# Prologue reordering across the scalar, vector and tensor engines: demodulation squares and roots, the style-to-scale chain, one LoRA add, and the warm-up matmuls

A Trainium2 kernel in raw Bass, reviewed for correctness before it was run.

## The reference

~~~python
import numpy as np
import jax
import jax.numpy as jnp
def _softmax(x, axis=-1):
    return jax.nn.softmax(x, axis=axis)
def _gelu(x):
    return jax.nn.gelu(x, approximate=True)
def _silu(x):
    return jax.nn.silu(x)
def _sigmoid(x):
    return jax.nn.sigmoid(x)
def _layernorm(x, axis=-1, eps=1e-05):
    m = jnp.mean(x, axis=axis, keepdims=True)
    v = jnp.var(x, axis=axis, keepdims=True)
    return (x - m) / jnp.sqrt(v + eps)
def _scatter_add(tgt, idx, src, axis=0):
    return tgt.at[idx].add(src)
def _segment_sum(src, seg, n):
    return jax.ops.segment_sum(src, seg, n)
kernel_name = 'mk_adaln_ffn_d1_seqx_r8_67c5cd'
def setup_inputs(seed: int=0):
    np.random.seed(seed)
    _w = jnp.asarray
    def _rec_inputs():
        import jax
        import jax.numpy as jnp
        _rk = jax.random.key(seed)
        x = -0.0003929 + 0.9999 * jax.random.normal(jax.random.fold_in(_rk, 1), (64, 32, 512), jnp.float32)
        _lenS = 32 - jax.random.randint(jax.random.fold_in(_rk, 7), (64,), 0, max(1, 32 // 4) + 1, jnp.int32)
        _lenS2 = 32 - jax.random.randint(jax.random.fold_in(_rk, 8), (64,), 0, max(1, 32 // 4) + 1, jnp.int32)
        cond_512 = 0.00782532 + 1.00527 * jax.random.normal(jax.random.fold_in(_rk, 11), (64, 64), jnp.float32)
        return (x, cond_512)
    x, cond_512 = _rec_inputs()
    def _L0_cond_setup():
        import jax, jax.numpy as jnp
        from jax import lax
        import numpy as np
        CIN, COUT, K, STYLE_DIM = (32, 32, 3, 64)
        N_LAYERS = 4
        TYPES = ('same', 'upsample', 'same', 'downsample')
        SCALE = 1.0 / float(np.sqrt(CIN * K ** 2))
        EPS = 1e-08
        _BK = np.array([1.0, 3.0, 3.0, 1.0], dtype=np.float32)
        BLUR_K = _BK / _BK.sum()
        def _blur(x, kern, pad):
            B, C, _ = x.shape
            xp = jnp.pad(x, ((0, 0), (0, 0), (pad[0], pad[1])))
            w = jnp.broadcast_to(kern.astype(x.dtype)[None, None, :], (C, 1, kern.shape[0]))
            return lax.conv_general_dilated(xp, w, (1,), 'VALID', feature_group_count=C, dimension_numbers=('NCH', 'OIH', 'NCH'))
        def _conv_same(x, w):
            p = (K - 1) // 2
            return lax.conv_general_dilated(x[None], w, (1,), [(p, p)], dimension_numbers=('NCH', 'OIH', 'NCH'))[0]
        def _conv_down(x, w):
            return lax.conv_general_dilated(x[None], w, (2,), 'VALID', dimension_numbers=('NCH', 'OIH', 'NCH'))[0]
        def _conv_up(x, w_t):
            return lax.conv_transpose(x[None], w_t, (2,), 'VALID', dimension_numbers=('NCH', 'IOH', 'NCH'), transpose_kernel=True)[0]
        def _layer(x, style, w, b, mw, mb, typ):
            s = style @ mw.T + mb
            weight = SCALE * w * s[:, None, :, None]
            demod = lax.rsqrt(jnp.sum(weight * weight, axis=(2, 3)) + EPS)
            weight = weight * demod[:, :, None, None]
            blur_k = jnp.asarray(BLUR_K)
            if typ == 'same':
                out = jax.vmap(_conv_same)(x, weight) + b[None, :, None]
            elif typ == 'upsample':
                out = jax.vmap(_conv_up)(x, weight.transpose(0, 2, 1, 3)) + b[None, :, None]
                out = _blur(out, 2.0 * blur_k, (1, 1))
            elif typ == 'downsample':
                xb = _blur(x, blur_k, (2, 2))
                out = jax.vmap(_conv_down)(xb, weight) + b[None, :, None]
            else:
                raise NotImplementedError(typ)
            return out
        key = jax.random.key(seed)
        ks = jax.random.split(key, 6)
        B, L = (16, 512)
        return {'x': jax.random.normal(ks[0], (B, CIN, L), dtype=jnp.float32), 'style': jax.random.normal(ks[1], (B, STYLE_DIM), dtype=jnp.float32), 'weights': jax.random.normal(ks[2], (N_LAYERS, COUT, CIN, K), dtype=jnp.float32), 'biases': jax.random.normal(ks[3], (N_LAYERS, COUT), dtype=jnp.float32) * 0.1, 'mod_w': jax.random.normal(ks[4], (N_LAYERS, CIN, STYLE_DIM), dtype=jnp.float32) / np.sqrt(STYLE_DIM), 'mod_b': 1.0 + 0.1 * jax.random.normal(ks[5], (N_LAYERS, CIN), dtype=jnp.float32)}
    _L0_cond_all = _L0_cond_setup()
    _L0_cond_in = {k: v for k, v in _L0_cond_all.items() if k in ('weights', 'biases', 'mod_w', 'mod_b')}
    del _L0_cond_all
    def _L0_ffn_setup():
        import jax, jax.numpy as jnp
        import numpy as np
        B_, S, D_IN, D_OUT = (4, 256, 512, 512)
        N, RANK, ALPHA = (8, 16, 32)
        SCALE = ALPHA / RANK
        key = jax.random.key(seed)
        kx, ka, kb, kw, kbias = jax.random.split(key, 5)
        x = jax.random.normal(kx, (B_, S, D_IN), dtype=jnp.float32)
        lora_A = jax.random.normal(ka, (N, RANK, D_IN), dtype=jnp.float32) * (1.0 / np.sqrt(D_IN))
        lora_B = jax.random.normal(kb, (N, D_OUT, RANK), dtype=jnp.float32) * (1.0 / np.sqrt(RANK))
        W = jax.random.normal(kw, (D_OUT, D_IN), dtype=jnp.float32) * (1.0 / np.sqrt(D_IN))
        bias = jax.random.normal(kbias, (D_OUT,), dtype=jnp.float32) * 0.01
        lora_weights = jnp.full((N,), 1.0 / N, dtype=jnp.float32)
        return {'x': x, 'lora_A': lora_A, 'lora_B': lora_B, 'W': W, 'bias': bias, 'lora_weights': lora_weights}
    _L0_ffn_all = _L0_ffn_setup()
    _L0_ffn_in = {k: v for k, v in _L0_ffn_all.items() if k in ('lora_A', 'lora_B', 'W', 'bias', 'lora_weights')}
    del _L0_ffn_all
    return {'x': x, 'cond_512': cond_512, 'L0_cond_weights': _L0_cond_in['weights'], 'L0_cond_biases': _L0_cond_in['biases'], 'L0_cond_mod_w': _L0_cond_in['mod_w'], 'L0_cond_mod_b': _L0_cond_in['mod_b'], 'L0_ffn_lora_A': _L0_ffn_in['lora_A'], 'L0_ffn_lora_B': _L0_ffn_in['lora_B'], 'L0_ffn_W': _L0_ffn_in['W'], 'L0_ffn_bias': _L0_ffn_in['bias'], 'L0_ffn_lora_weights': _L0_ffn_in['lora_weights']}
def reference(x, cond_512, L0_cond_weights, L0_cond_biases, L0_cond_mod_w, L0_cond_mod_b, L0_ffn_lora_A, L0_ffn_lora_B, L0_ffn_W, L0_ffn_bias, L0_ffn_lora_weights):
    import jax
    import jax.numpy as jnp
    def _L0_cond_ref(x, style, weights, biases, mod_w, mod_b):
        import jax, jax.numpy as jnp
        from jax import lax
        import numpy as np
        CIN, COUT, K, STYLE_DIM = (32, 32, 3, 64)
        N_LAYERS = 4
        TYPES = ('same', 'upsample', 'same', 'downsample')
        SCALE = 1.0 / float(np.sqrt(CIN * K ** 2))
        EPS = 1e-08
        _BK = np.array([1.0, 3.0, 3.0, 1.0], dtype=np.float32)
        BLUR_K = _BK / _BK.sum()
        def _blur(x, kern, pad):
            B, C, _ = x.shape
            xp = jnp.pad(x, ((0, 0), (0, 0), (pad[0], pad[1])))
            w = jnp.broadcast_to(kern.astype(x.dtype)[None, None, :], (C, 1, kern.shape[0]))
            return lax.conv_general_dilated(xp, w, (1,), 'VALID', feature_group_count=C, dimension_numbers=('NCH', 'OIH', 'NCH'))
        def _conv_same(x, w):
            p = (K - 1) // 2
            return lax.conv_general_dilated(x[None], w, (1,), [(p, p)], dimension_numbers=('NCH', 'OIH', 'NCH'))[0]
        def _conv_down(x, w):
            return lax.conv_general_dilated(x[None], w, (2,), 'VALID', dimension_numbers=('NCH', 'OIH', 'NCH'))[0]
        def _conv_up(x, w_t):
            return lax.conv_transpose(x[None], w_t, (2,), 'VALID', dimension_numbers=('NCH', 'IOH', 'NCH'), transpose_kernel=True)[0]
        def _layer(x, style, w, b, mw, mb, typ):
            s = style @ mw.T + mb
            weight = SCALE * w * s[:, None, :, None]
            demod = lax.rsqrt(jnp.sum(weight * weight, axis=(2, 3)) + EPS)
            weight = weight * demod[:, :, None, None]
            blur_k = jnp.asarray(BLUR_K)
            if typ == 'same':
                out = jax.vmap(_conv_same)(x, weight) + b[None, :, None]
            elif typ == 'upsample':
                out = jax.vmap(_conv_up)(x, weight.transpose(0, 2, 1, 3)) + b[None, :, None]
                out = _blur(out, 2.0 * blur_k, (1, 1))
            elif typ == 'downsample':
                xb = _blur(x, blur_k, (2, 2))
                out = jax.vmap(_conv_down)(xb, weight) + b[None, :, None]
            else:
                raise NotImplementedError(typ)
            return out
        out = x
        for i, typ in enumerate(TYPES):
            out = _layer(out, style, weights[i], biases[i], mod_w[i], mod_b[i], typ)
        return out
    def _L0_ffn_ref(x, lora_A, lora_B, W, bias, lora_weights):
        import jax, jax.numpy as jnp
        import numpy as np
        B_, S, D_IN, D_OUT = (4, 256, 512, 512)
        N, RANK, ALPHA = (8, 16, 32)
        SCALE = ALPHA / RANK
        h = jnp.einsum('bsd,nrd->nbsr', x, lora_A)
        coef = (SCALE * lora_weights)[:, None, None]
        lora_out = jnp.einsum('nbsr,nor->bso', h, lora_B * coef)
        base = jnp.einsum('bsd,od->bso', x, W) + bias
        return base + lora_out
    x = x + _L0_ffn_ref(_L0_cond_ref(x, cond_512, L0_cond_weights, L0_cond_biases, L0_cond_mod_w, L0_cond_mod_b), L0_ffn_lora_A, L0_ffn_lora_B, L0_ffn_W, L0_ffn_bias, L0_ffn_lora_weights)
    return x
_drawn_inputs = setup_inputs
def setup_inputs(seed=0):
    import zlib
    import numpy as np
    out = dict(_drawn_inputs(seed))
    spreads = {'L0_ffn_lora_weights': (0.125, 0.2)}
    factors = {'L0_ffn_bias': 7.827}
    for name, (base, spread) in spreads.items():
        noise = np.random.default_rng([zlib.crc32(name.encode()), seed]).standard_normal(out[name].shape)
        drawn = base * np.exp(spread * noise) if base else spread * noise
        out[name] = jnp.asarray(drawn.astype(out[name].dtype))
    for name, factor in factors.items():
        out[name] = (out[name] * factor).astype(out[name].dtype)
    return out
~~~

## The kernel before

This version passed the check below.

Parts that the change does not touch are left out, as marked.

~~~python
from contextlib import ExitStack
import numpy as np
import concourse.bass as bass
from concourse import mybir
F32 = mybir.dt.float32
F32R = mybir.dt.float32r
ALU = mybir.AluOpType
ACT = mybir.ActivationFunctionType
B, C, L = 64, 32, 512
LAYERS, K, STYLE = 4, 3, 64
RANKS = 128
P = 128
POS = P // C
J = L // POS
OCT = 8
QUAD = 4
NOCT = B // OCT
HALVES = OCT // QUAD
TAPS = 6
SCALE = 1.0 / float(np.sqrt(C * K ** 2))
LORA_SCALE = 32 / 16
EPS = 1e-8
SPLIT = [(1, 0), (0, 1), (0, 0)]
BLUR = [1 / 8, 3 / 8, 3 / 8, 1 / 8]
W0T, W2T, W1F, W0F, W1T, W2F, W3F = range(7)
def build(nc, wpack, style, cols, lora_a, lora_b, wt, bias, x_blocks, x_edges, x_rows, out):
    ctx = ExitStack()
    with ctx:
        def sb(name, shape, dtype=F32):
            return ctx.enter_context(nc.sbuf_tensor(name, shape, dtype))
        def pair(name, shape):
            return [sb(f"{name}_hi", shape, F32R), sb(f"{name}_lo", shape, F32R)]
        def pb(name, shape):
            return ctx.enter_context(nc.psum_tensor(name, shape, F32))
        def sem(name):
            return ctx.enter_context(nc.semaphore(name))
        w_sb = sb("w_sb", [P, 7, K * C])
        style_sb = sb("style_sb", [STYLE, LAYERS * P + B])
        cols_sb = sb("cols_sb", [P, 9])
# ... lines 40 to 54 left out
        s1t_pair = pair("s1t_pair", [P, 10 * C])
        s0f = sb("s0f", [P, 12 * C])
        s2f = sb("s2f", [P, 12 * C])
        s1f = sb("s1f", [P, 16 * C])
# ... lines 59 to 61 left out
        sty2 = sb("sty2", [P, LAYERS, B])
        root = sb("root", [P, LAYERS, B])
        root01 = sb("root01", [P, B])
        dem1 = sb("dem1", [P, B])
        dem2 = sb("dem2", [P, B])
        dem3 = sb("dem3", [P, B])
        eps_col = sb("eps_col", [P, 1])
        act_warm = sb("act_warm", [P, 1])
        wsq = sb("wsq", [C, LAYERS, K, POS, C])
        sc_t = sb("sc_t", [P, B])
        sc_v = sb("sc_v", [P, B])
        sc_y0 = sb("sc_y0", [P, B])
        bs_y0 = sb("bs_y0", [P, B])
        bs_v = sb("bs_v", [P, B])
        bs_t = sb("bs_t", [P, B])
        bs_end = sb("bs_end", [P, B])
        out_scale = sb("out_scale", [P, B // QUAD])
        out_const = sb("out_const", [P, B // QUAD])
        const_rep = sb("const_rep", [P, B])
        full_t = sb("full_t", [P, 2, OCT, C])
        full_v = sb("full_v", [P, 2, OCT, C])
        full_y0 = sb("full_y0", [P, 2, OCT, C])
        a_t = pair("a_t", [P, 2, OCT, C])
        a_v = pair("a_v", [P, 2, OCT, C])
        a_y0 = pair("a_y0", [P, 2, OCT, C])
        taps = sb("taps", [P, 3, POS, OCT, C])
        e_x = sb("e_x", [P, 4, B])
        e_y0 = sb("e_y0", [P, 7, B])
        e_v = sb("e_v", [P, 8, B])
        e_t = sb("e_t", [P, 8, B])
        e_const = sb("e_const", [P, B])
        e_diff = sb("e_diff", [P, 2, B])
        e_out = sb("e_out", [P, 2, P], F32R)
        ident = sb("ident", [P, P])
        y_half = [sb(f"y_half{h}", [P, 2, POS, QUAD, C], F32R) for h in range(HALVES)]
        w_pair = pair("w_pair", [P, POS, L])
        r_half = [sb(f"r_half{h}", [P, L]) for h in range(HALVES)]
        o_half = [sb(f"o_half{h}", [P, L]) for h in range(HALVES)]
        coef = sb("coef", [P, 1])
        lora_bc = sb("lora_bc", [P, L])
        w_part = sb("w_part", [P, 2, L])
        w_fold = sb("w_fold", [P, L])
        w_total = sb("w_total", [P, L])
        warm = sb("warm", [P, L], F32R)
        ones = sb("ones", [P, P])
        ps_y = [pb(f"ps_y{h}", [P, L]) for h in range(HALVES)]
        ps_z = [pb(f"ps_z{h}", [P, L]) for h in range(HALVES)]
        ps_av = pb("ps_av", [P, L])
        ps_ay0 = pb("ps_ay0", [P, L])
        ps_h = pb("ps_h", [P, L])
        ps_h4 = pb("ps_h4", [P, L])
        LORA_BANK = [ps_h, ps_h4, ps_y[1], ps_y[0]]
        e_dram = nc.dram_tensor("edge_rows", [2, 2 * POS, B, C], F32, kind="Internal").ap()
        ld_style = sem("ld_style")
        ld_cols = sem("ld_cols")
        ld_w = sem("ld_w")
        ld_xe = sem("ld_xe")
        ld_wt = sem("ld_wt")
        ld_lora_a = sem("ld_lora_a")
        ld_lora_b = sem("ld_lora_b")
        ld_bias = sem("ld_bias")
        ld_x = [sem(f"ld_x{h}") for h in range(HALVES)]
        ld_r = [sem(f"ld_r{h}") for h in range(HALVES)]
        zeroed = sem("zeroed")
        warm_ready = sem("warm_ready")
        taps_zeroed = sem("taps_zeroed")
        ident_zero = sem("ident_zero")
        ident_ready = sem("ident_ready")
        strip_t = sem("strip_t")
        strip_s1t = sem("strip_s1t")
        split_high = sem("split_high")
        split_low = sem("split_low")
        strip_f = sem("strip_f")
        ve = sem("ve")
        coef_ready = sem("coef_ready")
        sty_ready = sem("sty_ready")
        demod_in = sem("demod_in")
        squared = sem("squared")
        blur3_ready = sem("blur3_ready")
        w3_ready = sem("w3_ready")
        blur1_step = sem("blur1_step")
        blur1r_ready = sem("blur1r_ready")
        sty_mm = sem("sty_mm")
        dem_mm = sem("dem_mm")
        rooted = sem("rooted")
        lora_mm = sem("lora_mm")
        lora_added = sem("lora_added")
# ... lines 149 to 190 left out
        def every_other(t, q, k0):
            return t[q, :].rearrange("c (k o) -> c k o", o=C)[:, k0:min(k0 + 5, TAPS):2, :]
        def repeated(kind):
            return w_sb[0:C, kind, :].rearrange("c (k o) -> c k o", o=C).unsqueeze(2).broadcast_to([C, K, POS, C])
        @block.sync
        def _(sp):
            sp.dma_start(style_sb[:, :], style).then_inc(ld_style, 16)
            sp.dma_start(w_sb[:, :, :].rearrange("p k f -> p (k f)"), wpack).then_inc(ld_w, 16)
            sp.dma_start(x_edge[:, :, :], x_edges).then_inc(ld_xe, 16)
            sp.dma_start(w_eff[:, :, :].rearrange("p q o -> p (q o)"), wt).then_inc(ld_wt, 16)
# ... lines 201 to 234 left out
            with sp.Fori(0, NOCT - 1) as i:
                octet(i, False)
            octet(NOCT - 1, True)
            for h in range(HALVES):
                sp.wait_ge(stored[h], 16 * NOCT)
        @block.gpsimd
        def _(pool):
            nc.gpsimd.memset(warm[:, :].bitcast(F32), 0.0).then_inc(warm_ready, 1)
            nc.gpsimd.memset(ones[:, :], 1.0)
            nc.gpsimd.memset(eps_col[:, :], EPS)
            for t in (blur3r, blur1r, blur1, s2t, s0t, s0f, s1t, s2f, s3f, s1f):
                nc.gpsimd.memset(t[:, :], 0.0)
            for h in range(HALVES):
# ... lines 248 to 256 left out
            pool.wait_ge(zeroed, 1)
            pool.wait_ge(ld_w, 16)
            def place(strip, kind):
                for p in range(POS):
                    q = slice(p * C, (p + 1) * C)
                    nc.gpsimd.tensor_copy(strip[q, p * C:(p + K) * C], w_sb[q, kind, :]).then_inc(strip_t, 1)
            place(s2t, W2T)
            pool.wait_ge(strip_t, POS)
            pool.wait_ge(ld_xe, 16)
            pool.wait_ge(sty_ready, 1)
            nc.gpsimd.tensor_tensor(e_x[:, :, :], x_edge[:, :, :], sty[:, 0:1, :].broadcast_to([P, 4, B]),
                                    ALU.mult).then_inc(e_in, 1)
            pool.wait_ge(e_in, 1)
            place(s0t, W0T)
            pool.wait_ge(strip_t, 2 * POS)
            for k in range(2):
                nc.gpsimd.tensor_scalar(w1_blur[:, k, :], w_sb[:, W1F, :], 2.0 * BLUR[k], None,
                                        ALU.mult).then_inc(blur1_step, 1)
            pool.wait_ge(blur1_step, 2)
            for j in range(len(BLUR)):
# ... lines 277 to 291 left out
            for q in range(POS):
                pool.wait_ge(w_high, q + 1)
                nc.gpsimd.tensor_tensor(w_pair[1][:, q, :], w_eff[:, q, :], w_pair[0][:, q, :].bitcast(F32),
                                        ALU.subtract).then_inc(w_low, 1)
                pool.wait_ge(w_low, q + 1)
            pool.wait_ge(lora_added, POS)
            for k in range(2):
                nc.gpsimd.tensor_tensor(w_part[:, k, :], w_eff[:, 2 * k, :], w_eff[:, 2 * k + 1, :],
                                        ALU.add).then_inc(w_parts, 1)
                pool.wait_ge(w_parts, k + 1)
            nc.gpsimd.tensor_tensor(w_fold[:, :], w_part[:, 0, :], w_part[:, 1, :], ALU.add).then_inc(wfold_ready, 1)
            pool.wait_ge(wfold_ready, 1)
            pool.wait_ge(ld_bias, 16)
            def octet(i):
                for h in range(HALVES):
                    pool.wait_ge(ld_r[h], 16 * (i + 1))
                    nc.gpsimd.tensor_tensor(r_half[h][:, :], r_half[h][:, :], bias_sb[:, :],
                                            ALU.add).then_inc(r_biased[h], 1)
                    pool.wait_ge(r_biased[h], i + 1)
            with pool.Fori(0, NOCT) as i:
                octet(i)
        @block.scalar
        def _(act):
            act.dma_start(cols_sb[:, :], cols).then_inc(ld_cols, 16)
            act.dma_start(lora_b_sb[:, :], lora_b).then_inc(ld_lora_b, 16)
            act.dma_start(lora_a_sb[:, :, :].rearrange("r j q -> r (j q)"), lora_a).then_inc(ld_lora_a, 16)
            act.dma_start(bias_sb[:, :], bias.broadcast_to([P, L])).then_inc(ld_bias, 16)
            act.wait_ge(zeroed, 1)
            nc.scalar.activation(act_warm[:, :], eps_col[:, :], ACT.Sqrt)
            act.wait_ge(ld_cols, 16)
            nc.scalar.mul(coef[:, :], cols_sb[:, 8:9], LORA_SCALE).then_inc(coef_ready, 1)
            act.wait_ge(coef_ready, 1)
            act.wait_ge(ld_lora_b, 16)
            nc.scalar.activation(lora_bc[:, :], lora_b_sb[:, :], ACT.Copy, scale=coef[:, 0:1]).then_inc(lora_ready, 1)
            def place(strip, at, src, n):
                for p in range(POS):
                    q = slice(p * C, (p + 1) * C)
                    nc.scalar.activation(strip[q, at(p) * C:(at(p) + n) * C].rearrange("c (k o) -> c k o", o=C),
                                         src(p, q), ACT.Copy).then_inc(strip_f, 1)
            def shift_taps(n):
                act.wait_ge(h_ready, n + 1)
                for q, rows, src, blocks in ((2, slice(64, P), slice(0, 64), slice(0, 3)),
                                             (2, slice(0, 64), slice(64, P), slice(1, 3)),
                                             (3, slice(96, P), slice(0, 32), slice(0, 3)),
                                             (1, slice(0, 32), slice(96, P), slice(1, 3))):
                    before = slice(blocks.start - 1, blocks.stop - 1) if blocks.start else blocks
                    nc.scalar.activation(taps[rows, blocks, q, :, :].rearrange("p g b c -> p g (b c)"),
                                         taps[src, before, 0, :, :].rearrange("p g b c -> p g (b c)"),
                                         ACT.Copy).then_inc(taps_moved, 1)
            def high(full, parts, full_sem, high_sem, n):
                act.wait_ge(full_sem, n + 1)
                nc.scalar.activation(parts[0][:, :, :, :], full[:, :, :, :], ACT.Copy).then_inc(high_sem, 1)
            def high_w(q):
                act.wait_ge(lora_added, q + 1)
                nc.scalar.activation(w_pair[0][:, q, :], w_eff[:, q, :], ACT.Copy).then_inc(w_high, 1)
            act.wait_ge(ld_w, 16)
            place(s0f, lambda p: p + 3, lambda p, q: w_sb[q, W0F, :].rearrange("c (k o) -> c k o", o=C), K)
            act.wait_ge(dem_mm, 1)
            nc.scalar.activation(root[:, 2, :], ps_av[:, 2 * B:3 * B], ACT.Sqrt, bias=eps_col[:, :]).then_inc(rooted, 1)
            act.wait_ge(blur3_ready, 1)
            for p in range(POS):
                q = slice(p * C, (p + 1) * C)
                nc.scalar.activation(w3_taps[q, :, :],
                                     blur3r[q, :].rearrange("c (k o) -> c k o", o=C)[:, 3 - p:6 - p:2, :],
                                     ACT.Copy).then_inc(w3_ready, 1)
            for l, kind in ((3, W3F), (0, W0F), (1, W1T)):
                nc.scalar.activation(wsq[:, l, :, :, :], repeated(kind), ACT.Square).then_inc(squared, 1)
            act.wait_ge(dem_mm, 2)
            nc.scalar.activation(root[:, 0:2, :].rearrange("p l b -> p (l b)"), ps_z[1][:, 0:2 * B],
                                 ACT.Sqrt, bias=eps_col[:, :])
            nc.scalar.activation(root[:, 3, :], ps_z[1][:, 3 * B:4 * B], ACT.Sqrt,
                                 bias=eps_col[:, :]).then_inc(rooted, 1)
            act.wait_ge(blur1r_ready, 1)
            for p in range(POS):
                q = slice(p * C, (p + 1) * C)
                first = {0: -2, 1: -1, 2: -1, 3: 0}[p]
                nc.scalar.activation(s1t[q, (first + 4) * C:(first + 7) * C].rearrange("c (k o) -> c k o", o=C),
                                     every_other(blur1r, q, 4 - p + 2 * first), ACT.Copy).then_inc(strip_s1t, 1)
            act.wait_ge(blur1_step, 2 + len(BLUR))
            place(s1f, lambda p: 2 * p + 2, lambda p, q: blur1[q, :].rearrange("c (k o) -> c k o", o=C), TAPS)
            act.wait_ge(strip_t, POS)
            nc.scalar.activation(s2t_pair[0][:, :], s2t[:, :], ACT.Copy).then_inc(split_high, 1)
            place(s2f, lambda p: p + 3, lambda p, q: w_sb[q, W2F, :].rearrange("c (k o) -> c k o", o=C), K)
            act.wait_ge(strip_t, 2 * POS)
            nc.scalar.activation(s0t_pair[0][:, :], s0t[:, :], ACT.Copy).then_inc(split_high, 1)
            act.wait_ge(strip_s1t, POS)
            nc.scalar.activation(s1t_pair[0][:, :], s1t[:, :], ACT.Copy).then_inc(split_high, 1)
            place(s3f, lambda p: p // 2 + 3, lambda p, q: every_other(blur3r, q, 3 - p + 2 * (p // 2 - 1)), 3)
            high_w(0)
            high_w(1)
            high_w(2)
            shift_taps(0)
            high(full_t, a_t, at_full, at_high, 1)
            high_w(3)
            high(full_v, a_v, av_full, av_high, 1)
            def octet(i, walk=True, start=True):
                first = isinstance(i, int) and i == 0
                for h in range(HALVES):
                    if h == 0 and walk and not first:
                        high(full_v, a_v, av_full, av_high, i + 1)
                    act.wait_ge(conv_mm[h], i + 1)
                    if not first:
                        act.wait_ge(z_mm[h], i)
                    nc.scalar.activation(y_half[h][:, 0, :, :, :].rearrange("j q b c -> j b q c"),
                                         ps_y[h][:, :].rearrange("j (b q c) -> j b q c", b=QUAD, q=POS),
# ... lines 397 to 403 left out
            octet(0)
            with act.Fori(1, NOCT - 2) as i:
                octet(i)
            octet(NOCT - 2, start=False)
            octet(NOCT - 1, walk=False, start=False)
        @block.vector
        def _(dve):
# ... lines 411 to 415 left out
            V = nc.vector
            dve.wait_ge(ld_w, 16)
            w2 = repeated(W2F)
            V.tensor_tensor(wsq[:, 2, :, :, :], w2, w2, ALU.mult).then_inc(demod_in, 1)
            dve.wait_ge(sty_mm, 1)
            dve.wait_ge(ld_cols, 16)
            for l in range(LAYERS):
                last = V.tensor_scalar(sty[:, l, :], ps_z[0][:, l * B:(l + 1) * B], cols_sb[:, l:l + 1], SCALE,
                                       ALU.add, ALU.mult)
            last.then_inc(sty_ready, 1)
            dve.wait_ge(sty_ready, 1)
            V.tensor_tensor(sty2[:, :, :], sty[:, :, :], sty[:, :, :], ALU.mult).then_inc(demod_in, 1)
            def blur(j, *kernels, signal=None):
                for dst, kind, gain in kernels:
                    part = dst[:, j * C:(j + K) * C]
                    last = V.scalar_tensor_tensor(part, w_sb[:, kind, :], gain * BLUR[j], part, ALU.mult, ALU.add)
                if signal is None:
                    link(last)
                else:
                    last.then_inc(signal, 1)
            dve.wait_ge(zeroed, 1)
            blur(0, (blur3r, W3F, 1.0))
            V.tensor_scalar(bs_end[:, :], sty[:, 2, :], cols_sb[:, 5:6], -2.0 * BLUR[0], ALU.mult, ALU.mult)
            blur(1, (blur3r, W3F, 1.0))
            V.tensor_scalar(bs_v[:, :], sty[:, 2, :], cols_sb[:, 5:6], 2.0, ALU.mult, ALU.mult)
            blur(2, (blur3r, W3F, 1.0))
            V.tensor_scalar(bs_t[:, :], sty[:, 3, :], cols_sb[:, 6:7], None, ALU.mult)
            blur(3, (blur3r, W3F, 1.0), signal=blur3_ready)
            V.tensor_tensor(sc_v[:, :], sty[:, 2, :], sty[:, 1, :], ALU.mult)
            dve.wait_ge(rooted, 1)
            link(V.reciprocal(dem2[:, :], root[:, 2, :]))
            link(V.tensor_tensor(sc_t[:, :], sty[:, 3, :], dem2[:, :], ALU.mult))
            def start_taps(col):
                for slot in range(2):
                    last = V.tensor_tensor(full_t[:, slot, :, :],
                                           w3_taps[:, slot, :].unsqueeze(1).broadcast_to([P, OCT, C]),
                                           over_c(sc_t[:, col]), ALU.mult)
                last.then_inc(at_full, 1)
            def low(full, parts, high_sem, ready, n):
                dve.wait_ge(high_sem, n)
                V.tensor_tensor(parts[1][:, :, :, :], full[:, :, :, :], parts[0][:, :, :, :].bitcast(F32),
                                ALU.subtract).then_inc(ready, 1)
            dve.wait_ge(w3_ready, POS)
            start_taps(slice(0, OCT))
            blur(0, (blur1r, W1T, 2.0))
            dve.wait_ge(rooted, 2)
            V.tensor_tensor(root01[:, :], root[:, 0, :], root[:, 1, :], ALU.mult)
            blur(1, (blur1r, W1T, 2.0))
            blur(2, (blur1r, W1T, 2.0))
            blur(3, (blur1r, W1T, 2.0), signal=blur1r_ready)
            def scale_av(col):
                V.tensor_tensor(full_v[:, :, :, :], ps_av[:, :].rearrange("p (s b c) -> p s b c", s=2, b=OCT),
                                sc_v[:, col].unsqueeze(1).unsqueeze(3).broadcast_to([P, 2, OCT, C]),
                                ALU.mult).then_inc(av_full, 1)
            def scale_ay0(col):
                V.tensor_tensor(full_y0[:, :, :, :], ps_ay0[:, :].rearrange("p (s b c) -> p s b c", s=2, b=OCT),
                                sc_y0[:, col].unsqueeze(1).unsqueeze(3).broadcast_to([P, 2, OCT, C]),
                                ALU.mult).then_inc(ay0_full, 1)
            def scale_h(col):
                V.tensor_tensor(taps[:, 0:2, 0, :, :], ps_h[:, :].rearrange("p (s b c) -> p s b c", s=2, b=OCT),
                                sty[:, 0, col].unsqueeze(1).unsqueeze(3).broadcast_to([P, 2, OCT, C]), ALU.mult)
                V.tensor_tensor(taps[0:C, 2, 0, :, :], ps_h4[0:C, 0:OCT * C].rearrange("p (b c) -> p b c", b=OCT),
                                sty[0:C, 0, col].unsqueeze(2).broadcast_to([C, OCT, C]),
                                ALU.mult).then_inc(h_ready, 1)
            def add_lora(q):
                dve.wait_ge(lora_mm, q + 1)
                dve.wait_ge(ld_wt, 16)
                V.tensor_tensor(w_eff[:, q, :], w_eff[:, q, :], LORA_BANK[q][:, :], ALU.add).then_inc(lora_added, 1)
            dve.wait_ge(av_mm, 1)
            scale_av(slice(0, OCT))
            V.reciprocal(dem1[:, :], root[:, 1, :])
            link(V.reciprocal(sc_y0[:, :], root01[:, :]))
            link(V.tensor_scalar(bs_y0[:, :], dem1[:, :], cols_sb[:, 4:5], None, ALU.mult))
            V.tensor_copy(e_y0[:, 0:7:3, :], bs_y0[:, :].unsqueeze(1).broadcast_to([P, 3, B]))
            dve.wait_ge(edge_mm, 1)
            two = [P, 2, B]
            y0_left, y0_right = e_y0[:, 2:6:3, :], e_y0[:, 1:5:3, :]
            for k, dst in ((0, y0_left), (1, y0_right)):
                last = V.tensor_tensor(dst, ps_y[0][:, 2 * k * B:2 * (k + 1) * B].rearrange("p (k b) -> p k b", b=B),
                                       sc_y0[:, :].unsqueeze(1).broadcast_to(two), ALU.mult)
            link(last)
            for dst in (y0_left, y0_right):
                last = V.tensor_tensor(dst, dst, bs_y0[:, :].unsqueeze(1).broadcast_to(two), ALU.add)
            last.then_inc(e_stage, 1)
            add_lora(0)
            dve.wait_ge(ay0_mm, 1)
            scale_ay0(slice(0, OCT))
            add_lora(1)
            add_lora(2)
            def end_stage(dst, src, scale, shift):
                eight = [P, 8, B]
                link(V.tensor_tensor(dst[:, :, :], src[:, :].rearrange("p (k b) -> p k b", b=B),
                                     scale[:, :].unsqueeze(1).broadcast_to(eight), ALU.mult))
                return V.tensor_tensor(dst[:, :, :], dst[:, :, :], shift[:, :].unsqueeze(1).broadcast_to(eight),
                                       ALU.add)
            dve.wait_ge(edge_mm, 2)
            link(end_stage(e_v, ps_z[0], sc_v, bs_v))
            V.tensor_tensor(e_v[0:C, 0, :], e_v[0:C, 0, :], bs_end[0:C, :], ALU.add)
            V.tensor_tensor(e_v[P - C:P, 7, :], e_v[P - C:P, 7, :], bs_end[P - C:P, :],
                            ALU.add).then_inc(e_stage, 1)
            dve.wait_ge(h_mm, 1)
            dve.wait_ge(taps_zeroed, 1)
            scale_h(slice(0, OCT))
            start_taps(slice(OCT, 2 * OCT))
            add_lora(3)
            dve.wait_ge(edge_mm, 3)
            end_stage(e_t, ps_z[1], sc_t, bs_t).then_inc(e_stage, 1)
            low(full_t, a_t, at_high, at_ready, 1)
            V.reciprocal(dem3[:, :], root[:, 3, :])
            dve.wait_ge(edge_mm, 4)
            link(V.tensor_copy(e_const[:, :], ps_z[0][:, B:2 * B]))
            V.tensor_tensor(e_diff[:, :, :], ps_z[0][:, 0:3 * B].rearrange("p (k b) -> p k b", b=B)[:, 0:3:2, :],
                            e_const[:, :].unsqueeze(1).broadcast_to(two), ALU.subtract).then_inc(e_stage, 1)
            link(V.tensor_tensor(const_rep[:, :], e_const[:, :], dem3[:, :], ALU.mult))
            dve.wait_ge(av_mm, 2)
            scale_av(slice(OCT, 2 * OCT))
            low(full_v, a_v, av_high, av_ready, 1)
            dve.wait_ge(turned_mm, 1)
            link(V.tensor_copy(e_out[:, 0, :], ps_z[1][:, 0:P]))
            V.tensor_tensor(e_out[:, 1, :], ps_z[1][:, 0:P], e_out[:, 0, :].bitcast(F32),
                            ALU.subtract).then_inc(e_rows, 1)
            for r in range(QUAD):
                q = slice(r * C, (r + 1) * C)
                V.tensor_copy(out_scale[q, :], dem3[q, r:B:QUAD])
                last = V.tensor_scalar(out_const[q, :], const_rep[q, r:B:QUAD], cols_sb[q, 7:8], None, ALU.add)
            link(last)
            def copy_w_total():
                dve.wait_ge(wtot_mm, 1)
                V.tensor_copy(w_total[:, :], ps_z[0][:, :]).then_inc(wtot_copied, 1)
                dve.wait_ge(wtot_copied, 1)
            def octet(i, walk=True, start=True):
                def col(n):
                    return slice(n * OCT, (n + 1) * OCT) if isinstance(n, int) else bass.ds(n * OCT, OCT)
                def row(t, h):
                    return t[:, bass.ds(i * HALVES + h, 1)]
                def add_const(h):
                    dve.wait_ge(r_biased[h], i + 1)
                    V.scalar_tensor_tensor(r_half[h][:, :], w_total[:, :], row(out_const, h), r_half[h][:, :],
                                           ALU.mult, ALU.add).then_inc(r_const[h], 1)
                def y_low_part(h):
                    dve.wait_ge(y_high[h], i + 1)
# ... lines 557 to 569 left out
                    low(full_y0, a_y0, ay0_high, ay0_ready, i + 1)
                y_low_part(1)
                if first:
                    copy_w_total()
                if walk:
                    dve.wait_ge(h_mm, i + 2)
                    scale_h(col(i + 1))
                if start:
                    start_taps(col(i + 2))
                for h in range(HALVES):
                    add_const(h)
                for h in range(HALVES):
                    dve.wait_ge(z_mm[h], i + 1)
                    dve.wait_ge(r_const[h], i + 1)
                    if not (isinstance(i, int) and i == 0):
                        dve.wait_ge(stored[h], 16 * i)
                    V.scalar_tensor_tensor(o_half[h][:, :], ps_z[h][:, :], row(out_scale, h), r_half[h][:, :],
                                           ALU.mult, ALU.add).then_inc(o_ready[h], 1)
                    if start and h == 0:
                        low(full_t, a_t, at_high, at_ready, i + 2)
            octet(0)
            with dve.Fori(1, NOCT - 2) as i:
                octet(i)
            octet(NOCT - 2, start=False)
            octet(NOCT - 1, walk=False, start=False)
        @block.tensor
        def _(pe):
            mm = nc.tensor.matmul
            def keep_warm(n):
                for _ in range(n):
                    mm(ps_ay0[:, :], warm[:, 0:P], warm[:, :], start=True, stop=True)
            pe.wait_ge(warm_ready, 1)
            keep_warm(8)
            pe.wait_ge(ld_style, 16)
            for l in range(LAYERS):
                last = mm(ps_z[0][:, l * B:(l + 1) * B], style_sb[:, l * P:(l + 1) * P],
                          style_sb[:, LAYERS * P:], start=True, stop=True)
            last.then_inc(sty_mm, 1)
            def lora(q):
                mm(LORA_BANK[q][:, :], lora_a_sb[:, :, q], lora_bc[:, :],
                   start=True, stop=True).then_inc(lora_mm, 1)
            keep_warm(7)
            pe.wait_ge(demod_in, 2)
            def sum_squares(dst, l):
                for k in range(K):
                    last = mm(dst[:, l * B:(l + 1) * B], wsq[:, l, k, :, :].rearrange("i r o -> i (r o)"),
                              sty2[0:C, l, :], start=(k == 0), stop=(k == K - 1))
                return last
            sum_squares(ps_av, 2).then_inc(dem_mm, 1)
            pe.wait_ge(lora_ready, 1)
            pe.wait_ge(ld_lora_a, 16)
            lora(0)
            def walk(dst, *terms):
                passes = [(strip[pw], first, state[pm], slot) for strip, first, state, slot in terms
                          for pw, pm in (SPLIT if len(strip) == 2 else [(0, 0)])]
                for k, (strip, first, state, slot) in enumerate(passes):
                    last = mm(dst, window(strip, first), state[:, slot, :, :].rearrange("p b c -> p (b c)"),
                              start=(k == 0), stop=(k == len(passes) - 1))
                return last
            one, two = slice(0, OCT * C), slice(OCT * C, 2 * OCT * C)
            def walk_t_to_v(s2t_pair=s2t_pair, a_t=a_t):
                walk(ps_av[:, one], (s2t_pair, 0, a_t, 1))
                walk(ps_av[:, two], (s2t_pair, 2, a_t, 0)).then_inc(av_mm, 1)
            def walk_v_to_y0(s1t_pair=s1t_pair, a_v=a_v):
                walk(ps_ay0[:, one], (s1t_pair, 2, a_v, 0), (s1t_pair, 0, a_v, 1))
                walk(ps_ay0[:, two], (s1t_pair, 6, a_v, 0), (s1t_pair, 4, a_v, 1)).then_inc(ay0_mm, 1)
            def walk_y0_to_x(s0t_pair=s0t_pair, a_y0=a_y0):
                walk(ps_h4[:, one], (s0t_pair, 4, a_y0, 1))
                walk(ps_h[:, one], (s0t_pair, 0, a_y0, 0))
                walk(ps_h[:, two], (s0t_pair, 4, a_y0, 0), (s0t_pair, 0, a_y0, 1)).then_inc(h_mm, 1)
            def accumulate(*terms):
                for k, (dst, w, m) in enumerate(terms):
                    last = mm(dst, w, m, start=(k == 0), stop=(k == len(terms) - 1))
                return last
            def blocks(t, first, n, step=1):
                return t[:, first:first + (n - 1) * step + 1:step, :]
            def banked(ps, first, n, step=1):
                return blocks(ps[:, :].rearrange("p (k b) -> p k b", b=B), first, n, step)
            pe.wait_ge(strip_t, POS)
            pe.wait_ge(at_full, 1)
            walk_t_to_v([s2t], [full_t])
            for n, l in enumerate((3, 0, 1)):
                pe.wait_ge(squared, n + 1)
                last = sum_squares(ps_z[1], l)
            last.then_inc(dem_mm, 1)
            pe.wait_ge(strip_f, POS)
            pe.wait_ge(e_in, 1)
            p0 = ps_y[0]
            accumulate((banked(p0, 0, 4), window(s0f, 4), blocks(e_x, 0, 4)),
                       (banked(p0, 0, 2, 2), window(s0f, 0), blocks(e_x, 1, 2, 2)),
                       (banked(p0, 1, 2, 2), window(s0f, 8), blocks(e_x, 0, 2, 2))).then_inc(edge_mm, 1)
            lora(1)
            pe.wait_ge(av_full, 1)
            pe.wait_ge(strip_s1t, POS)
            walk_v_to_y0([s1t], [full_v])
            pe.wait_ge(e_stage, 1)
            pe.wait_ge(strip_f, 2 * POS)
            p1 = ps_z[0]
            accumulate((banked(p1, 0, 4), window(s1f, 4), blocks(e_y0, 2, 4)),
                       (banked(p1, 1, 3), window(s1f, 12), blocks(e_y0, 0, 3)))
            accumulate((banked(p1, 4, 4), window(s1f, 8), blocks(e_y0, 1, 4)),
                       (banked(p1, 4, 3), window(s1f, 0), blocks(e_y0, 4, 3))).then_inc(edge_mm, 1)
            lora(2)
            pe.wait_ge(ay0_full, 1)
            pe.wait_ge(lora_added, 2)
            walk_y0_to_x([s0t], [full_y0])
            pe.wait_ge(e_stage, 2)
            pe.wait_ge(strip_f, 3 * POS)
            p2 = ps_z[1]
            accumulate((banked(p2, 0, 8), window(s2f, 4), blocks(e_v, 0, 8)),
                       (banked(p2, 0, 3), window(s2f, 0), blocks(e_v, 5, 3)),
                       (banked(p2, 5, 3), window(s2f, 8), blocks(e_v, 0, 3)),
                       (banked(p2, 4, 2), window(s2f, 0), blocks(e_v, 2, 2)),
                       (banked(p2, 2, 2), window(s2f, 8), blocks(e_v, 4, 2)),
                       (banked(p2, 6, 1), window(s2f, 0), blocks(e_v, 1, 1)),
# ... lines 685 to 700 left out
            def turn_ends():
                pe.wait_ge(e_stage, 4)
                pe.wait_ge(ident_ready, 1)
                nc.tensor.transpose(ps_z[1][:, 0:P], e_diff[:, :, :].rearrange("p s b -> p (s b)"),
                                    ident[:, :]).then_inc(turned_mm, 1)
            def sum_w():
                pe.wait_ge(wfold_ready, 1)
                mm(ps_z[0][:, :], ones[:, :], w_fold[:, :], start=True, stop=True).then_inc(wtot_mm, 1)
            def convolve(h):
                for b in range(QUAD):
                    s = h * QUAD + b
                    for g in range(3):
                        last = mm(ps_y[h][:, b * P:(b + 1) * P], x_half[h][:, b, g:g + J],
                                  taps[:, g, :, s, :], start=(g == 0), stop=(g == 2))
                last.then_inc(conv_mm[h], 1)
            def feed_forward(h):
                for q in range(POS):
                    for k, (py, pw) in enumerate(SPLIT):
                        last = mm(ps_z[h][:, :], y_half[h][:, py, q, :, :].rearrange("j b c -> j (b c)"),
                                  w_pair[pw][:, q, :], start=(q == 0 and k == 0), stop=(q == POS - 1 and k == 2))
                last.then_inc(z_mm[h], 1)
# ... lines 722 to 753 left out
            with pe.Fori(1, NOCT - 1) as i:
                octet(i, False)
            octet(NOCT - 1, True)
_OUT = (B, C, L)
def kernel(**inputs):
# ... lines 759 to 766 left out
    wpack = np.tile(np.stack(kinds, 1).reshape(C, 7 * K * C), (POS, 1))
# ... lines 768 to 771 left out
    cols = np.concatenate([np.tile(a["L0_cond_mod_b"].T, (POS, 1)), np.tile(a["L0_cond_biases"].T, (POS, 1)), lw], 1)
# ... lines 773 to 786 left out
    args = [nc.dram_tensor(k, v.shape, F32, kind="ExternalInput").ap() for k, v in arrays.items()]
    res = nc.dram_tensor("out", (B * C, L), F32, kind="ExternalOutput").ap()
# ... lines 789 to 792 left out
~~~

## The change

The change shortens the critical path of the prologue. ScalarE computes the squared weights of layers 3 and 0 as soon as the packed weights land. TensorE sums those two layers before the first walk, leaving only layer 1 for afterwards. VectorE no longer stops for the second batch of roots in the middle of the `blur1r` accumulation; it takes them after the first `scale_av`, and the last LoRA add moves behind the work that feeds the tensor engine. The warm-up matmuls become narrower and more numerous, so the PE leaves warm-up at a finer grain.

~~~diff
--- before.py
+++ after.py
@@ -101,9 +101,9 @@
         lora_bc = sb("lora_bc", [P, L])
         w_part = sb("w_part", [P, 2, L])
         w_fold = sb("w_fold", [P, L])
         w_total = sb("w_total", [P, L])
-        warm = sb("warm", [P, L], F32R)
+        warm = sb("warm", [P, 2 * P], F32R)
         ones = sb("ones", [P, P])
         ps_y = [pb(f"ps_y{h}", [P, L]) for h in range(HALVES)]
         ps_z = [pb(f"ps_z{h}", [P, L]) for h in range(HALVES)]
         ps_av = pb("ps_av", [P, L])
@@ -318,8 +318,13 @@
             act.dma_start(bias_sb[:, :], bias.broadcast_to([P, L])).then_inc(ld_bias, 16)
             act.wait_ge(zeroed, 1)
             nc.scalar.activation(act_warm[:, :], eps_col[:, :], ACT.Sqrt)
             act.wait_ge(ld_cols, 16)
+            act.wait_ge(ld_w, 16)
+            def square(l, kind):
+                nc.scalar.activation(wsq[:, l, :, :, :], repeated(kind), ACT.Square).then_inc(squared, 1)
+            square(3, W3F)
+            square(0, W0F)
             nc.scalar.mul(coef[:, :], cols_sb[:, 8:9], LORA_SCALE).then_inc(coef_ready, 1)
             act.wait_ge(coef_ready, 1)
             act.wait_ge(ld_lora_b, 16)
             nc.scalar.activation(lora_bc[:, :], lora_b_sb[:, :], ACT.Copy, scale=coef[:, 0:1]).then_inc(lora_ready, 1)
@@ -343,20 +348,18 @@
                 nc.scalar.activation(parts[0][:, :, :, :], full[:, :, :, :], ACT.Copy).then_inc(high_sem, 1)
             def high_w(q):
                 act.wait_ge(lora_added, q + 1)
                 nc.scalar.activation(w_pair[0][:, q, :], w_eff[:, q, :], ACT.Copy).then_inc(w_high, 1)
-            act.wait_ge(ld_w, 16)
-            place(s0f, lambda p: p + 3, lambda p, q: w_sb[q, W0F, :].rearrange("c (k o) -> c k o", o=C), K)
             act.wait_ge(dem_mm, 1)
             nc.scalar.activation(root[:, 2, :], ps_av[:, 2 * B:3 * B], ACT.Sqrt, bias=eps_col[:, :]).then_inc(rooted, 1)
             act.wait_ge(blur3_ready, 1)
             for p in range(POS):
                 q = slice(p * C, (p + 1) * C)
                 nc.scalar.activation(w3_taps[q, :, :],
                                      blur3r[q, :].rearrange("c (k o) -> c k o", o=C)[:, 3 - p:6 - p:2, :],
                                      ACT.Copy).then_inc(w3_ready, 1)
-            for l, kind in ((3, W3F), (0, W0F), (1, W1T)):
-                nc.scalar.activation(wsq[:, l, :, :, :], repeated(kind), ACT.Square).then_inc(squared, 1)
+            square(1, W1T)
+            place(s0f, lambda p: p + 3, lambda p, q: w_sb[q, W0F, :].rearrange("c (k o) -> c k o", o=C), K)
             act.wait_ge(dem_mm, 2)
             nc.scalar.activation(root[:, 0:2, :].rearrange("p l b -> p (l b)"), ps_z[1][:, 0:2 * B],
                                  ACT.Sqrt, bias=eps_col[:, :])
             nc.scalar.activation(root[:, 3, :], ps_z[1][:, 3 * B:4 * B], ACT.Sqrt,
@@ -457,10 +460,8 @@
                                 ALU.subtract).then_inc(ready, 1)
             dve.wait_ge(w3_ready, POS)
             start_taps(slice(0, OCT))
             blur(0, (blur1r, W1T, 2.0))
-            dve.wait_ge(rooted, 2)
-            V.tensor_tensor(root01[:, :], root[:, 0, :], root[:, 1, :], ALU.mult)
             blur(1, (blur1r, W1T, 2.0))
             blur(2, (blur1r, W1T, 2.0))
             blur(3, (blur1r, W1T, 2.0), signal=blur1r_ready)
             def scale_av(col):
@@ -482,8 +483,10 @@
                 dve.wait_ge(ld_wt, 16)
                 V.tensor_tensor(w_eff[:, q, :], w_eff[:, q, :], LORA_BANK[q][:, :], ALU.add).then_inc(lora_added, 1)
             dve.wait_ge(av_mm, 1)
             scale_av(slice(0, OCT))
+            dve.wait_ge(rooted, 2)
+            V.tensor_tensor(root01[:, :], root[:, 0, :], root[:, 1, :], ALU.mult)
             V.reciprocal(dem1[:, :], root[:, 1, :])
             link(V.reciprocal(sc_y0[:, :], root01[:, :]))
             link(V.tensor_scalar(bs_y0[:, :], dem1[:, :], cols_sb[:, 4:5], None, ALU.mult))
             V.tensor_copy(e_y0[:, 0:7:3, :], bs_y0[:, :].unsqueeze(1).broadcast_to([P, 3, B]))
@@ -516,12 +519,12 @@
             dve.wait_ge(h_mm, 1)
             dve.wait_ge(taps_zeroed, 1)
             scale_h(slice(0, OCT))
             start_taps(slice(OCT, 2 * OCT))
-            add_lora(3)
             dve.wait_ge(edge_mm, 3)
             end_stage(e_t, ps_z[1], sc_t, bs_t).then_inc(e_stage, 1)
             low(full_t, a_t, at_high, at_ready, 1)
+            add_lora(3)
             V.reciprocal(dem3[:, :], root[:, 3, :])
             dve.wait_ge(edge_mm, 4)
             link(V.tensor_copy(e_const[:, :], ps_z[0][:, B:2 * B]))
             V.tensor_tensor(e_diff[:, :, :], ps_z[0][:, 0:3 * B].rearrange("p (k b) -> p k b", b=B)[:, 0:3:2, :],
@@ -596,20 +599,20 @@
         def _(pe):
             mm = nc.tensor.matmul
             def keep_warm(n):
                 for _ in range(n):
-                    mm(ps_ay0[:, :], warm[:, 0:P], warm[:, :], start=True, stop=True)
+                    mm(ps_ay0[:, 0:2 * P], warm[:, 0:P], warm[:, :], start=True, stop=True)
             pe.wait_ge(warm_ready, 1)
-            keep_warm(8)
+            keep_warm(17)
             pe.wait_ge(ld_style, 16)
             for l in range(LAYERS):
                 last = mm(ps_z[0][:, l * B:(l + 1) * B], style_sb[:, l * P:(l + 1) * P],
                           style_sb[:, LAYERS * P:], start=True, stop=True)
             last.then_inc(sty_mm, 1)
             def lora(q):
                 mm(LORA_BANK[q][:, :], lora_a_sb[:, :, q], lora_bc[:, :],
                    start=True, stop=True).then_inc(lora_mm, 1)
-            keep_warm(7)
+            keep_warm(10)
             pe.wait_ge(demod_in, 2)
             def sum_squares(dst, l):
                 for k in range(K):
                     last = mm(dst[:, l * B:(l + 1) * B], wsq[:, l, k, :, :].rearrange("i r o -> i (r o)"),
@@ -618,8 +621,11 @@
             sum_squares(ps_av, 2).then_inc(dem_mm, 1)
             pe.wait_ge(lora_ready, 1)
             pe.wait_ge(ld_lora_a, 16)
             lora(0)
+            pe.wait_ge(squared, 2)
+            for l in (3, 0):
+                sum_squares(ps_z[1], l)
             def walk(dst, *terms):
                 passes = [(strip[pw], first, state[pm], slot) for strip, first, state, slot in terms
                           for pw, pm in (SPLIT if len(strip) == 2 else [(0, 0)])]
                 for k, (strip, first, state, slot) in enumerate(passes):
@@ -647,12 +653,10 @@
                 return blocks(ps[:, :].rearrange("p (k b) -> p k b", b=B), first, n, step)
             pe.wait_ge(strip_t, POS)
             pe.wait_ge(at_full, 1)
             walk_t_to_v([s2t], [full_t])
-            for n, l in enumerate((3, 0, 1)):
-                pe.wait_ge(squared, n + 1)
-                last = sum_squares(ps_z[1], l)
-            last.then_inc(dem_mm, 1)
+            pe.wait_ge(squared, 3)
+            sum_squares(ps_z[1], 1).then_inc(dem_mm, 1)
             pe.wait_ge(strip_f, POS)
             pe.wait_ge(e_in, 1)
             p0 = ps_y[0]
             accumulate((banked(p0, 0, 4), window(s0f, 4), blocks(e_x, 0, 4)),
~~~

## The check

The check is the build for the chip, then a run in the instruction-level simulator with its race detector on. The run must end, and the outputs must be finite and agree with the reference within bounds. The ways it can end:

A. it passes
B. a data race: two accesses to the same memory (SBUF, PSUM or DRAM) that nothing orders, a PSUM bank conflict among them
C. a semaphore race: a wait that different increments can meet, or an increment or clear that is not ordered with a wait and can change what the wait sees
D. deadlock or hang: instructions wait on each other for ever, whether the build finds the cycle, the simulator stops, or the run times out
E. NaN or inf turns up in an output or on the way
F. wrong values: finite, but they differ from the reference by more than the check allows
G. a read of memory that was never written or still holds another tile's data, or an access out of bounds
H. the build refuses the kernel: no space, an operand or instruction that the hardware rules do not allow, or a check of the builder such as low-precision accumulation
I. the chip stops the program with an error

## The review, before the run

**VectorE scale chain (least trusted).** The old code computed `root01` before `blur(1, (blur1r, W1T, 2.0))`. That call ends in `link(last)`, an increment of `ve` with a wait. By the time `V.reciprocal(sc_y0[:, :], root01[:, :])` ran, the write of `root01` was known to be complete.

The new order is:
- `dve.wait_ge(rooted, 2)`
- `V.tensor_tensor(root01[:, :], root[:, 0, :], root[:, 1, :], ALU.mult)`
- `V.reciprocal(dem1[:, :], root[:, 1, :])`
- `link(V.reciprocal(sc_y0[:, :], root01[:, :]))`

The `rooted` wait precedes the write. The `link` comes after the read. `root01` carries no increment, and no wait lies between its producer and its consumer, only one unrelated reciprocal.

The Trainium skill's VectorE page says that the pipeline drain does not make a same-engine read-after-write safe without a semaphore. It also reports that one intervening op removed the stale read on silicon, so the values may well be right. A detector that works from semaphores has no ordering edge here, however.

The kernel's own habits suggest that an intervening op is not accepted. `link(V.reciprocal(sc_y0...))` exists so that `bs_y0` may read `dem1`, which is already one instruction further back. The `y0_left`/`y0_right` pair is linked although each dependent add has an op between it and its producer. ScalarE likewise waits on its own `coef_ready`. No unsynchronised same-engine read-after-write is visible in the old version.

**`wsq` and `squared`.** ScalarE writes slices 3 and 0 after `act.wait_ge(ld_w, 16)`, and slice 1 later. VectorE writes only slice 2. PE waits for 2 and then 3; all three increments come from ScalarE in order. `sty2` is covered by `pe.wait_ge(demod_in, 2)`. Safe.

**`ps_z[1]`.** PE now writes layers 3 and 0 early and layer 1 after the walk. The groups are sequential, on disjoint columns, each complete before the next `start=True`. A start clears written-bits and leaves the finished sums intact. ScalarE reads only after `dem_mm` reaches 2, which the last group raises. The edge stage reuses the bank after `e_stage` 2, which follows VectorE's wait on `rooted` 2. Safe.

**`s0f` and `strip_f`.** The order s0f, s1f, s2f, s3f is unchanged, at four increments each, so the thresholds `POS`, `2 * POS` and `3 * POS` keep their meaning. The zeroing is covered by the early `act.wait_ge(zeroed, 1)`.

**Progress.** ScalarE's first two squares need only loads and `zeroed`, so PE's wait for `squared` 2 is met. Layer 1's square needs `blur3_ready` and `dem_mm` 1, both earlier than PE's wait for 3. VectorE reaches `rooted` 2 after `av_mm` 1; PE raises `dem_mm` 2 after that walk without needing VectorE. `blur1r_ready` now comes sooner. No cycle.

**`add_lora(3)`.** It now follows `low(full_t, a_t, at_high, at_ready, 1)`. ScalarE issues `high(full_t, ...)` before `high_w(3)`, so `at_high` does not wait for `lora_added` 4. `edge_mm` 3 is not behind that count in the visible PE code. Its source bank is `ps_y[0]`; the wait before the first `convolve(0)` is in omitted lines. If that wait relied on `e_stage` 3 or `at_ready`, it would be a second data race.

**Warm-up.** `warm` is 256 columns, is zeroed whole, and its matmuls target `ps_ay0[:, 0:2 * P]`. Nothing reads that result, and both halves of the bank are rewritten by `walk_v_to_y0`. Shapes match and the smaller tile saves space.

**Numerics.** The formulas, the F32 and F32R formats and the split passes are unchanged.

Chances: A 17%, B 76%, C 2%, D 2%, E 0.5%, F 1%, G 0.5%, H 0.5%, I 0.5%.

Forecast: B

## The result

The version failed with a data race.

~~~text
RaceCondition: Single-core race (core 0)
READ(root01) without proper synchronization with prior op WRITE(root01) which is DVE instruction #24, but this READ is only synchronized with DVE instructions through #21.
Prior Instruction I-439 : DVE TensorTensor wait:S[rooted]>=2 out=[dt.float32@root01_set:[[64, 128], [1, 64]]] in=[dt.float32@root_set:[[256, 128], [1, 64]], dt.float32@root_set+64:[[256, 128], [1, 64]]] op=AluOpType.mult 
Current Instruction I-441 : DVE Reciprocal out=[dt.float32@sc_y0_set:[[64, 128], [1, 64]]] in=[dt.float32@root01_set:[[64, 128], [1, 64]]]  update:S[ve]++1
~~~

## The repair

A later version passed the same check. Against the failing version:

~~~diff
--- before.py
+++ after.py
@@ -479,19 +479,19 @@
                                 sty[0:C, 0, col].unsqueeze(2).broadcast_to([C, OCT, C]),
                                 ALU.mult).then_inc(h_ready, 1)
             def add_lora(q):
                 dve.wait_ge(lora_mm, q + 1)
                 dve.wait_ge(ld_wt, 16)
                 V.tensor_tensor(w_eff[:, q, :], w_eff[:, q, :], LORA_BANK[q][:, :], ALU.add).then_inc(lora_added, 1)
             dve.wait_ge(av_mm, 1)
             scale_av(slice(0, OCT))
             dve.wait_ge(rooted, 2)
-            V.tensor_tensor(root01[:, :], root[:, 0, :], root[:, 1, :], ALU.mult)
+            link(V.tensor_tensor(root01[:, :], root[:, 0, :], root[:, 1, :], ALU.mult))
             V.reciprocal(dem1[:, :], root[:, 1, :])
             link(V.reciprocal(sc_y0[:, :], root01[:, :]))
             link(V.tensor_scalar(bs_y0[:, :], dem1[:, :], cols_sb[:, 4:5], None, ALU.mult))
             V.tensor_copy(e_y0[:, 0:7:3, :], bs_y0[:, :].unsqueeze(1).broadcast_to([P, 3, B]))
             dve.wait_ge(edge_mm, 1)
             two = [P, 2, B]
             y0_left, y0_right = e_y0[:, 2:6:3, :], e_y0[:, 1:5:3, :]
             for k, dst in ((0, y0_left), (1, y0_right)):
                 last = V.tensor_tensor(dst, ps_y[0][:, 2 * k * B:2 * (k + 1) * B].rearrange("p (k b) -> p k b", b=B),
~~~

## Why

**The fault.** The change moves two VectorE lines from between the first and second `blur1r` taps to a point after `scale_av(slice(0, OCT))`:

- `dve.wait_ge(rooted, 2)`
- `V.tensor_tensor(root01[:, :], root[:, 0, :], root[:, 1, :], ALU.mult)`

The instruction writing `root01` raises no semaphore, in either place. At the old place it needed none of its own. The next instruction was `blur(1, (blur1r, W1T, 2.0))`, which ends in `link(last)`. Once VectorE had passed that link, the earlier write of `root01` was known to be finished, long before its reader.

At the new place only `V.reciprocal(dem1[:, :], root[:, 1, :])` stands between the write and the read in `link(V.reciprocal(sc_y0[:, :], root01[:, :]))`. The link on that line is raised when the reading instruction ends. The wait for `rooted` comes before the write, so it cannot order the read behind that write. Nothing orders the read behind the write.

**The numbers in the message.** The VectorE instructions up to that point can be counted from one, all of them straight-line code:

- 1: the layer-2 square into `wsq`
- 2 to 5: the four `sty` slices
- 6: `sty2`
- 7 to 13: the four `blur3r` taps interleaved with `bs_end`, `bs_v` and `bs_t`
- 14 to 16: `sc_v`, `dem2`, `sc_t`
- 17 and 18: the first `start_taps`
- 19 to 22: the four `blur1r` taps
- 23: `scale_av`
- 24: `root01`

So "DVE instruction #24" is the write. "Only synchronized with DVE instructions through #21" names the third `blur1r` tap, `blur(2, (blur1r, W1T, 2.0))`, the last linked one. The fourth tap signals `blur1r_ready` and `scale_av` signals `av_full`. VectorE waits on neither, so its knowledge of its own progress stays at 21. I-439 is the write and I-441 the read, with room for exactly the `dem1` reciprocal between them.

The body of `link` is in omitted lines. Its increment is printed in the message as `update:S[ve]++1` on the linked reciprocal. Its wait is inferred from the count of 21 and from how the code uses it.

**The repair.** It alters one line, wrapping the `root01` multiply in `link(...)`. VectorE now increments `ve` when the multiply completes and waits for that before it goes on, so the read in the `sc_y0` reciprocal comes after the write. This adds the missing ordering edge to the program. It does not merely hide the access from the check.

**What had nothing to do with it.** The repaired version keeps every other part of the change and passes. That covers the earlier squares, the two early `sum_squares` into `ps_z[1]`, the moved `place(s0f, ...)`, the later `add_lora(3)` and the narrower `warm`. None of them is a fault under this check.

**What is not settled.** No run shows the values the failing version would have produced. Putting the link on the `dem1` reciprocal instead should also order the write before the read, since an in-order wait on a later instruction covers the earlier one (not run).

## On a chip

Harm on a chip is possible in principle but not shown: the Trainium skill's VectorE page says the drain does not make a same-engine read-after-write safe. It also reports that one intervening VectorE op removed the stale read in the cases measured, and here the `dem1` reciprocal intervenes, so the values would probably be right. No run on a chip is shown for this kernel.

## The review in hindsight

The forecast was right and named the exact pair. The deciding step was to ask what had ordered `root01` at its old place. The review found that `blur(1, (blur1r, W1T, 2.0))` ends in `link(last)` and that the move leaves this link in front of the write. It then checked the two other candidates: "The `rooted` wait precedes the write. The `link` comes after the read."

It weighed the skill's measurement that one intervening op removes the stale read against the kernel's own habit of linking pairs that already have an op between them, and sided with the habit. The tool message agrees: an intervening `dem1` reciprocal does not count as synchronisation.

The reservation about `add_lora(3)` and the bank `ps_y[0]` is closed by the repaired version, which leaves that move in place and passes.

## What to carry to other kernels

When an instruction is moved, list the waits that used to fall between it and each reader, and check whether a wait that covers its completion still does. A result with no semaphore of its own may have been covered only by a neighbour's. A wait before the write, or an increment on the reader, does not order the pair. Under this race detector an unrelated instruction between two on the same VectorE queue is no ordering, even where the skill's measurement found that such an op removed the stale read.
